# A change to a kernel

A Trainium2 kernel in raw Bass. Each change is traced through the code before it is run; then its result is given, and at the end why.

## The kernel

This version passes the check below.

~~~python
import concourse.bass as bass
from concourse import mybir
from contextlib import ExitStack
F32 = mybir.dt.float32
I32 = mybir.dt.int32
U32 = mybir.dt.uint32
ALU = mybir.AluOpType
ACT = mybir.ActivationFunctionType
AX = mybir.AxisListType
P = 128
EPS = 1e-5
TINY = 1e-18
RSQRT_BITS = 1597463007.0
RSQRT_STEPS = 3
def gnn_moe_kernel(nc, x, adj, gnn_w, gnn_b, gate_w, gate_b, w1, b1, w2, b2, gamma, beta, out):
    N, D = x.shape
    E, _, F = w1.shape
    FT = F // P
    K = 2
    TB = 4
    ROWS = TB * P
    GROUPS = N // ROWS
    JC = 1024
    CHUNKS = N // JC
    RING = 4
    PAIRS = JC // (2 * P)
    PPG = CHUNKS * PAIRS
    WSLOTS = 2
    HALF = TB // 2
    REGION = N + P
    TILES = K * N // P + E
    SPARE = E * REGION
    U = 4
    assert TILES % U == 0
    adj_v = adj.rearrange("(g b p) j -> p g b j", b=TB, p=P)
    out_v = out.rearrange("(g b p) d -> p g b d", b=TB, p=P)
    x_v = x.rearrange("(t p) d -> p t d", p=P)
    rows_in = nc.dram_tensor("rows_in", [SPARE + E * P, D], F32).ap()
    rows_out = nc.dram_tensor("rows_out", [TILES * P, D], F32).ap()
    results_v = rows_out.rearrange("(n u p) d -> p n u d", u=U, p=P)
    ctx = ExitStack()
    with ctx:
        def sb(name, shape, dt=F32):
            return ctx.enter_context(nc.sbuf_tensor(name, shape, dt))
        def sem(name):
            return ctx.enter_context(nc.semaphore(name))
        chunk = sb("chunk", [P, RING, TB, JC])
        wT = sb("wT", [P, WSLOTS, 2 * ROWS])
        msg = sb("msg", [P, N // P, D])
        xs = sb("xs", [P, N // P, D])
        w1s = sb("w1s", [P, E, F])
        w2s = sb("w2s", [P, FT, E, D])
        b1_bc = sb("b1_bc", [P, E, F])
        b2_bc = sb("b2_bc", [P, E, D])
        gws = sb("gws", [P, E])
        wgs = sb("wgs", [P, D])
        bg_bc = sb("bg_bc", [P, D])
        gb_bc = sb("gb_bc", [P, E])
        gamma_bc = sb("gamma_bc", [P, D])
        beta_bc = sb("beta_bc", [P, D])
        ident = sb("ident", [P, P])
        ones = sb("ones", [P, P])
        before = sb("before", [P, P])
        tiny = sb("tiny", [P, 1])
        minus2 = sb("minus2", [P, 1])
        zeros = sb("zeros", [P, D])
        pool_carrier = sb("pool_carrier", [1, 3])
        carrier = sb("carrier", [1, 2])
        iota_e = sb("iota_e", [P, E])
        region0 = sb("region0", [P, E])
        y = sb("y", [P, TB, D])
        yT = sb("yT", [P, ROWS])
        accT = yT
        stats = sb("stats", [P, TB, 6])
        mv = sb("mv", [P, N // P, 2])
        rstd = sb("rstd", [P, N // P])
        var = sb("var", [P, TB])
        nt = sb("nt", [P, TB])
        rs = sb("rs", [P, TB])
        logits = sb("logits", [P, TB, E])
        top8 = sb("top8", [P, TB, 8])
        idx8 = sb("idx8", [P, TB, 8], U32)
        idxf = sb("idxf", [P, TB, K])
        dv = sb("dv", [P, TB])
        ed = sb("ed", [P, TB])
        share = sb("share", [P, N // P, K])
        hot = sb("hot", [P, K, TB, E])
        both = sb("both", [P, TB, E])
        rank = sb("rank", [P, TB, E])
        picked = sb("picked", [P, K, TB, E])
        rowf = sb("rowf", [P, K, TB])
        row_now = sb("row_now", [P, K, TB], I32)
        row_all = sb("row_all", [P, GROUPS, K * TB])
        nexts = sb("nexts", [P, E])
        ends = sb("ends", [1, E], I32)
        count = sb("count", [P, E])
        tiles_of = sb("tiles_of", [P, E])
        tiles_to = [sb(f"tiles_to{i}", [P, E]) for i in range(2)]
        steps128 = sb("steps128", [P, N // P])
        tile_no = sb("tile_no", [1, TILES])
        mv_now = sb("mv_now", [P, TB, 2])
        w_tab = sb("w_tab", [1, TILES], I32)
        r_tab = sb("r_tab", [1, TILES], I32)
        ring = chunk[:, :, :, :].rearrange("p r b j -> p (r b j)")
        rin = ring[:, 0:U * D].rearrange("p (u d) -> p u d", u=U)
        rT = ring[:, 512:512 + U * P].rearrange("p (u d) -> p u d", u=U)
        hs = ring[:, 1024:1024 + U * F].rearrange("p (u f) -> p u f", u=U)
        hT = ring[:, 2048:2048 + U * F].rearrange("p (u f) -> p u f", u=U)
        ro = ring[:, 3072:3072 + U * D].rearrange("p (u d) -> p u d", u=U)
        back = [ring[:, 4096 + i * 1024:5120 + i * 1024].rearrange("p (k d) -> p k d", k=K * TB) for i in range(2)]
        zs = [ring[:, i:i + ROWS].rearrange("p (b d) -> p b d", b=TB) for i in (6144, 8192)]
        fin = [ring[:, 6656 + i * ROWS:6656 + (i + 1) * ROWS].rearrange("p (b d) -> p b d", b=TB) for i in range(2)]
        row_back = [ring[:, 7680 + i * K * TB:7680 + (i + 1) * K * TB].bitcast(I32) for i in range(2)]
        moved = ring[:, 13312:13312 + GROUPS * K * TB * (E - 1)].rearrange("p (r e) -> p r e", e=E - 1)
        move = ring[:, 15360:15360 + GROUPS * K * TB]
        many = ring[0:1, 8192:8192 + TILES * E].rearrange("p (t e) -> p t e", e=E)
        tile_e = ring[0:1, 11264:11264 + TILES]
        tile_s = ring[0:1, 11456:11456 + TILES]
        over = ring[:, 12288:12288 + E * (N // P)].rearrange("p (e k) -> p e k", e=E)
        tp = [ctx.enter_context(nc.psum_tensor(f"tp{i}", [P, 2 * ROWS], F32)) for i in range(2)]
        acc = ctx.enter_context(nc.psum_tensor("acc", [P, ROWS], F32))
        sp_ = [ctx.enter_context(nc.psum_tensor(f"spare{i}", [P, ROWS], F32)) for i in range(2)]
        misc = ctx.enter_context(nc.psum_tensor("misc", [P, ROWS], F32))
        bank_x = [tp[0][:, 0:ROWS], tp[1][:, 0:ROWS], acc[:, :], sp_[0][:, :]]
        bank_y = [tp[0][:, ROWS:2 * ROWS], tp[1][:, ROWS:2 * ROWS], misc[:, :], sp_[1][:, :]]
        loaded = [sem(f"chunk_loaded{i}") for i in range(RING)]
        weights_in = sem("weights_in")
        x_in = sem("x_in")
        masked = sem("masked")
        logged = sem("logged")
        inverted = sem("inverted")
        squared = sem("squared")
        turned = sem("turned")
        weighted = sem("weighted")
        added = sem("added")
        accT_out = sem("accT_out")
        blank = sem("blank")
        zeros_ok = sem("zeros_ok")
        const_ok = sem("const_ok")
        vec = sem("vector_step")
        ln_ready = sem("ln_ready")
        misc_full = sem("misc_full")
        misc_read = sem("misc_read")
        hot_ready = sem("hot_ready")
        diff_ready = sem("diff_ready")
        exp_ready = sem("exp_ready")
        rows_ready = sem("rows_ready")
        carried = sem("carried")
        scattered = sem("scattered")
        y_free = sem("y_free")
        table_ready = sem("table_ready")
        spare_zero = sem("spare_zero")
        padded = sem("padded")
        all_in = sem("all_in")
        rin_full = [sem(f"rin_full{u}") for u in range(U)]
        rin_turned = sem("rin_turned")
        rT_ready = sem("rT_ready")
        hid_full = sem("hid_full")
        hs_ready = sem("hs_ready")
        hid_turned = sem("hid_turned")
        hT_ready = sem("hT_ready")
        o_full = sem("o_full")
        ro_ready = sem("ro_ready")
        ro_out = sem("ro_out")
        ro_free = sem("ro_free")
        idx_ready = sem("idx_ready")
        back_in = [sem(f"back_in{i}") for i in range(2)]
        fin_ready = sem("fin_ready")
        fin_free = sem("fin_free")
        stored = [sem(f"stored{i}") for i in range(2)]
        block = ctx.enter_context(nc.Block())
        W_DMAS = 9
        POOL_CONSTS = 8
        CONSTS = POOL_CONSTS + 2
        MISC = 4
        SETUP_MISC = 2
        def row(t):
            return t.rearrange("(a d) -> a d", a=1).partition_broadcast(P)
        @block.sync
        def _(sp):
            sp.dma_start(xs[:, :, :], x_v).then_inc(x_in, 16)
            def load(g, c):
                sp.dma_start(chunk[:, c % RING, :, :],
                             adj_v[:, g, :, c * JC:(c + 1) * JC]).then_inc(loaded[c % RING], 16)
            sp.dma_start(wgs[:, :], gnn_w).then_inc(x_in, 16)
            sp.dma_start(bg_bc[:, :], row(gnn_b)).then_inc(x_in, 16)
            for c in range(RING):
                load(0, c)
            for dst, src in ((gws[:, :], gate_w),
                             (gb_bc[:, :], row(gate_b)),
                             (w1s[:, :, :], w1.rearrange("e h f -> h e f")),
                             (w2s[:, 0, :, :], w2[:, 0:P, :].rearrange("e f h -> f e h")),
                             (w2s[:, 1, :, :], w2[:, P:2 * P, :].rearrange("e f h -> f e h")),
                             (b1_bc[:, :, :].rearrange("p e f -> p (e f)"), row(b1.rearrange("e f -> (e f)"))),
                             (b2_bc[:, :, :].rearrange("p e d -> p (e d)"), row(b2.rearrange("e d -> (e d)"))),
                             (gamma_bc[:, :], row(gamma)),
                             (beta_bc[:, :], row(beta))):
                sp.dma_start(dst, src).then_inc(weights_in, 16)
            def group(g, last):
                for c in range(CHUNKS):
                    if last and c + RING >= CHUNKS:
                        break
                    sp.wait_ge(turned, (g * CHUNKS + c + 1) * PAIRS)
                    n = c + RING
                    load(g + n // CHUNKS, n % CHUNKS)
            with sp.Fori(0, GROUPS - 1) as g:
                group(g, False)
            group(GROUPS - 1, True)
            sp.wait_ge(table_ready, 1)
            sp.wait_ge(all_in, 1)
            with sp.Fori(0, TILES // U) as n:
                for u in range(U):
                    r = sp.value_load(r_tab[0:1, bass.ds(n * U + u, 1)], min_val=0, max_val=SPARE + (E - 1) * P)
                    sp.wait_ge(rin_turned, n * U + u + 1)
                    sp.dma_start(rin[:, u, :], rows_in[bass.ds(r, P), :]).then_inc(rin_full[u], 16)
            sp.sem_inc(fin_free, 2)
            with sp.Fori(0, GROUPS // 2) as n:
                for i in range(2):
                    sp.wait_ge(fin_ready, 2 * n + i + 1)
                    sp.dma_start(out_v[:, 2 * n + i, :, :], fin[i]).then_inc(stored[i], 16)
                for i in range(2):
                    sp.wait_ge(stored[i], (n + 1) * 16)
                    sp.sem_inc(fin_free, 1)
            for i in range(2):
                sp.wait_ge(stored[i], GROUPS // 2 * 16)
        @block.gpsimd
        def _(pool):
            pool.memset(ident[:, :], 0.0).then_inc(blank, 1)
            pool.memset(before[:, :], 1.0).then_inc(blank, 1)
            pool.memset(ones[:, :], 1.0).then_inc(const_ok, 1)
            pool.memset(tiny[:, :], TINY).then_inc(const_ok, 1)
            pool.memset(zeros[:, :], 0.0).then_inc(zeros_ok, 1)
            pool.memset(pool_carrier[:, :], 0.0).then_inc(zeros_ok, 1)
            pool.iota(iota_e[:, :], pattern=[[1, E]], base=0, channel_multiplier=0,
                      allow_small_or_imprecise_dtypes=True).then_inc(const_ok, 1)
            pool.iota(region0[:, :], pattern=[[REGION, E]], base=0, channel_multiplier=0,
                      allow_small_or_imprecise_dtypes=True).then_inc(const_ok, 1)
            pool.iota(steps128[:, :], pattern=[[P, N // P]], base=0, channel_multiplier=0,
                      allow_small_or_imprecise_dtypes=True).then_inc(const_ok, 1)
            pool.iota(tile_no[:, :], pattern=[[1, TILES]], base=0, channel_multiplier=0,
                      allow_small_or_imprecise_dtypes=True).then_inc(const_ok, 1)
            pool.wait_ge(blank, 2)
            pool.affine_select(out=ident[:, :], in_=ident[:, :], compare_op=ALU.not_equal, fill=1.0,
                               base=0, pattern=[[-1, P]], channel_multiplier=1).then_inc(const_ok, 1)
            pool.affine_select(out=before[:, :], in_=before[:, :], compare_op=ALU.is_gt, fill=0.0,
                               base=0, pattern=[[1, P]], channel_multiplier=-1).then_inc(const_ok, 1)
            pool.wait_ge(zeros_ok, 2)
            for e in range(E):
                pool.dma_start(rows_in[SPARE + e * P:SPARE + (e + 1) * P, :], zeros[:, :]).then_inc(spare_zero, 16)
            def carry():
                pool.tensor_tensor(pool_carrier[0:1, 0:1], pool_carrier[0:1, 1:2], pool_carrier[0:1, 2:3],
                                   ALU.mult).then_inc(carried, 1)
            pool.sem_inc(y_free, 1)
            pool.sem_inc(carried, 1)
            with pool.Fori(0, GROUPS) as g:
                pool.wait_ge(carried, g + 1)
                pool.wait_ge(rows_ready, g + 1)
                carry()
                for k in range(K):
                    for b in range(TB):
                        pool.indirect_dma_start(
                            rows_in, bass.IndirectOffsetOnAxis(row_now[:, k, b:b + 1].bitcast(U32), 0),
                            y[:, b, :], None).then_inc(scattered, 16)
                pool.wait_ge(scattered, (g + 1) * K * TB * 16)
                pool.sem_inc(y_free, 1)
            pool.wait_ge(table_ready, 1)
            with pool.Fori(0, E) as e:
                end = pool.value_load(ends[0:1, bass.ds(e, 1)], min_val=0, max_val=SPARE - P)
                pool.dma_start(rows_in[bass.ds(end, P), :], zeros[:, :]).then_inc(padded, 16)
            pool.wait_ge(padded, E * 16)
            pool.wait_ge(spare_zero, E * 16)
            pool.sem_inc(all_in, 1)
            pool.sem_inc(ro_free, 1)
            with pool.Fori(0, TILES // U) as n:
                pool.wait_ge(ro_ready, (n + 1) * U)
                pool.dma_start(results_v[:, bass.ds(n, 1), :, :].rearrange("p a u d -> p (a u) d"),
                               ro).then_inc(ro_out, 16)
                pool.wait_ge(ro_out, (n + 1) * 16)
                pool.sem_inc(ro_free, 1)
            with pool.Fori(0, GROUPS // 2) as n:
                for i in range(2):
                    pool.wait_ge(carried, GROUPS + 2 * n + i + 1)
                    pool.wait_ge(idx_ready, 2 * n + i + 1)
                    carry()
                    for kb in range(K * TB):
                        pool.indirect_dma_start(
                            back[i][:, kb, :], None, rows_out,
                            bass.IndirectOffsetOnAxis(row_back[i][:, kb:kb + 1].bitcast(U32), 0)).then_inc(back_in[i], 16)
        @block.scalar
        def _(act):
            act.preload_act_table_set("natural_log_exp_and_others")
            act.sem_inc(weighted, 2)
            act.wait_ge(const_ok, CONSTS)
            def half(c, hb):
                return chunk[:, c % RING, hb * HALF:(hb + 1) * HALF, :]
            def log_half(g, c, hb):
                act.wait_ge(masked, (g * CHUNKS + c) * 2 + hb + 1)
                act.activation(half(c, hb), half(c, hb), ACT.Ln, bias=tiny[:, 0:1]).then_inc(logged, 1)
            def invert_half(g, c, hb):
                act.wait_ge(logged, (g * CHUNKS + c) * 2 + hb + 1)
                act.activation(half(c, hb), half(c, hb), ACT.Exp, scale=-1.0).then_inc(inverted, 1)
            def weigh(g, m):
                act.wait_ge(turned, g * PPG + m + 1)
                act.wait_ge(added, g * PPG + m + 1)
                act.activation(wT[:, m % WSLOTS, :], tp[m % 2][:, :], ACT.Exp, bias=minus2[:, 0:1],
                               scale=-2.0).then_inc(weighted, 1)
            def soften(g):
                act.wait_ge(diff_ready, g + 1)
                act.activation(ed[:, :], dv[:, :], ACT.Exp).then_inc(exp_ready, 1)
            def group(g, gate, last):
                for m in range(PPG):
                    c, k = divmod(m, PAIRS)
                    weigh(g, m)
                    n = c + 2
                    if not (last and n >= CHUNKS):
                        (log_half if k < 2 else invert_half)(g + n // CHUNKS, n % CHUNKS, k % 2)
                    if gate and m == 9:
                        soften(g - 1)
            for c in range(2):
                for hb in range(2):
                    log_half(0, c, hb)
                for hb in range(2):
                    invert_half(0, c, hb)
            group(0, False, False)
            with act.Fori(1, GROUPS - 1) as g:
                group(g, True, False)
            group(GROUPS - 1, True, True)
            soften(GROUPS - 1)
            with act.Fori(0, TILES // U) as n:
                for u in range(U):
                    act.wait_ge(rin_turned, U + n * U + u + 1)
                    act.activation(rT[:, u, :], bank_x[u][:, 0:P], ACT.Copy).then_inc(rT_ready, 1)
                for u in range(U):
                    act.wait_ge(hid_turned, n * U + u + 1)
                    act.activation(hT[:, u, :], bank_x[u][:, P:P + F], ACT.Relu).then_inc(hT_ready, 1)
        @block.vector
        def _(dve):
            steps = [0]
            def plain_next():
                dve.tensor_copy(carrier[0:1, 1:2], carrier[0:1, 0:1])
            def link(ins, base, plain=False):
                steps[0] += 1
                ins.then_inc(vec, 1)
                dve.wait_ge(vec, base + steps[0])
                if plain:
                    plain_next()
            def half(c, hb):
                return chunk[:, c % RING, hb * HALF:(hb + 1) * HALF, :]
            def mask_half(g, c, hb):
                if hb == 0:
                    dve.wait_ge(loaded[c % RING], (g * (CHUNKS // RING) + c // RING + 1) * 16)
                dve.scalar_tensor_tensor(out=half(c, hb), in0=half(c, hb), scalar=1.0, in1=half(c, hb),
                                         op0=ALU.is_lt, op1=ALU.mult).then_inc(masked, 1)
            def square_half(g, c, hb):
                dve.wait_ge(inverted, (g * CHUNKS + c) * 2 + hb + 1)
                dve.scalar_tensor_tensor(out=half(c, hb), in0=half(c, hb), scalar=2.0, in1=half(c, hb),
                                         op0=ALU.subtract, op1=ALU.mult).then_inc(squared, 1)
            def rows_norm(src, dst, base, last_inc=None):
                plain_next()
                for b in range(TB):
                    ins = dve.bn_stats(stats[:, b, :], src[:, b, :])
                link(ins, base, plain=True)
                for b in range(TB):
                    ins = dve.bn_aggr(mv_now[:, b, :], stats[:, b, :])
                link(ins, base)
                link(dve.tensor_scalar(var[:, :], mv_now[:, :, 1], EPS, None, ALU.add), base)
                link(dve.tensor_scalar(rs[:, :].bitcast(I32), var[:, :].bitcast(I32), -0.5, RSQRT_BITS,
                                       ALU.mult, ALU.add), base)
                for _ in range(RSQRT_STEPS):
                    link(dve.tensor_tensor(nt[:, :], rs[:, :], rs[:, :], ALU.mult), base)
                    link(dve.tensor_tensor(nt[:, :], nt[:, :], var[:, :], ALU.mult), base)
                    link(dve.tensor_scalar(nt[:, :], nt[:, :], -0.5, 1.5, ALU.mult, ALU.add), base)
                    link(dve.tensor_tensor(rs[:, :], rs[:, :], nt[:, :], ALU.mult), base)
                ins = normalise(src, dst, mv_now, rs)
                if last_inc is None:
                    link(ins, base)
                else:
                    ins.then_inc(last_inc, 1)
            def normalise(src, dst, mvs, rss):
                for b in range(TB):
                    ins = dve.tensor_scalar(dst[:, b, :], src[:, b, :], mvs[:, b, 0:1], rss[:, b:b + 1],
                                            ALU.subtract, ALU.mult)
                return ins
            def blocks(t, g):
                return t[:, bass.ds(g * TB, TB), :] if len(t.shape) == 3 else t[:, bass.ds(g * TB, TB)]
            dve.memset(minus2[:, :], -2.0).then_inc(const_ok, 1)
            dve.memset(carrier[:, :], 0.0).then_inc(const_ok, 1)
            dve.wait_ge(const_ok, CONSTS)
            for hb in range(2):
                mask_half(0, 0, hb)
            dve.sem_inc(misc_read, 1)
            dve.wait_ge(x_in, 3 * 16)
            NORM_STEPS = 4 + 4 * RSQRT_STEPS
            with dve.Fori(0, GROUPS) as g:
                base = g * NORM_STEPS
                steps[0] = 0
                rows_norm(blocks(xs, g), y, base, ln_ready)
                dve.wait_ge(misc_full, g * SETUP_MISC + 1)
                dve.tensor_copy(yT[:, :], misc[:, :]).then_inc(misc_read, 1)
                dve.wait_ge(misc_full, g * SETUP_MISC + 2)
                dve.tensor_tensor(blocks(msg, g), misc[:, :].rearrange("p (b d) -> p b d", b=TB),
                                  bg_bc[:, :].unsqueeze(1).to_broadcast([P, TB, D]), ALU.add).then_inc(misc_read, 1)
            for c in range(1, 3):
                for hb in range(2):
                    mask_half(0, c, hb)
            for hb in range(2):
                square_half(0, 0, hb)
            dve.wait_ge(weights_in, W_DMAS * 16)
            SETUP_ALL = GROUPS * NORM_STEPS
            GATE_STEPS = 10
            dve.tensor_copy(nexts[:, :], region0[:, :]).then_inc(vec, 1)
            dve.wait_ge(vec, SETUP_ALL + 1)
            def spread(t, shape):
                return t.to_broadcast(shape)
            def gate_sum(g):
                dve.wait_ge(added, (g + 1) * PPG + WSLOTS)
                dve.tensor_copy(accT[:, :], acc[:, :]).then_inc(accT_out, 1)
            def gate_base(g):
                return SETUP_ALL + 1 + g * (NORM_STEPS + GATE_STEPS)
            def gate_rows(g):
                base = gate_base(g)
                steps[0] = 0
                dve.wait_ge(misc_full, SETUP_MISC * GROUPS + g * MISC + 1)
                dve.tensor_tensor(blocks(xs, g), misc[:, :].rearrange("p (b d) -> p b d", b=TB),
                                  blocks(xs, g), ALU.add).then_inc(misc_read, 1)
                dve.wait_ge(misc_read, 1 + SETUP_MISC * GROUPS + g * MISC + 1)
                dve.wait_ge(y_free, g + 1)
                rows_norm(blocks(xs, g), y, base, ln_ready)
                dve.tensor_copy(blocks(mv, g), mv_now[:, :, :])
                dve.tensor_copy(blocks(rstd, g), rs[:, :])
            def gate_turn(g):
                dve.wait_ge(misc_full, SETUP_MISC * GROUPS + g * MISC + 2)
                dve.tensor_copy(yT[:, :], misc[:, :]).then_inc(misc_read, 1)
            def gate_choose(g):
                base = gate_base(g)
                results = SETUP_MISC * GROUPS + g * MISC
                dve.wait_ge(misc_full, results + 3)
                dve.tensor_tensor(logits[:, :, :], misc[:, 0:TB * E].rearrange("p (b e) -> p b e", b=TB),
                                  gb_bc[:, :].unsqueeze(1).to_broadcast([P, TB, E]), ALU.add).then_inc(misc_read, 1)
                dve.wait_ge(misc_read, 1 + results + 3)
                plain_next()
                for b in range(TB):
                    ins = dve.max(top8[:, b, :], logits[:, b, :])
                link(ins, base, plain=True)
                for b in range(TB):
                    ins = dve.max_index(idx8[:, b, :], top8[:, b, :], logits[:, b, :])
                link(ins, base)
                dve.tensor_tensor(dv[:, :], top8[:, :, 1], top8[:, :, 0], ALU.subtract).then_inc(diff_ready, 1)
                link(dve.tensor_copy(idxf[:, :, :], idx8[:, :, 0:K]), base)
                for k in range(K):
                    ins = dve.tensor_tensor(hot[:, k, :, :], iota_e[:, :].unsqueeze(1).to_broadcast([P, TB, E]),
                                            idxf[:, :, k:k + 1].to_broadcast([P, TB, E]), ALU.is_equal)
                link(ins, base)
                dve.tensor_tensor(both[:, :, :], hot[:, 0, :, :], hot[:, 1, :, :], ALU.add).then_inc(hot_ready, 1)
            def gate_place(g):
                base = gate_base(g)
                dve.wait_ge(misc_full, SETUP_MISC * GROUPS + g * MISC + 4)
                dve.tensor_tensor(rank[:, :, :], misc[:, 0:TB * E].rearrange("p (b e) -> p b e", b=TB),
                                  nexts[:, :].unsqueeze(1).to_broadcast([P, TB, E]), ALU.add).then_inc(vec, 1)
                steps[0] += 1
                dve.wait_ge(vec, base + steps[0])
                dve.tensor_tensor(nexts[:, :], misc[:, TB * E:(TB + 1) * E], nexts[:, :], ALU.add).then_inc(misc_read, 1)
                link(dve.tensor_tensor(picked[:, :, :, :], hot[:, :, :, :],
                                       rank[:, :, :].unsqueeze(1).to_broadcast([P, K, TB, E]), ALU.mult), base)
                link(dve.reduce_sum(rowf[:, :, :], picked[:, :, :, :], AX.X), base)
                dve.tensor_copy(row_all[:, bass.ds(g, 1), :].rearrange("p a k -> p (a k)"),
                                rowf[:, :, :].rearrange("p k b -> p (k b)"))
                dve.tensor_copy(row_now[:, :, :], rowf[:, :, :]).then_inc(rows_ready, 1)
                dve.wait_ge(exp_ready, g + 1)
                link(dve.tensor_scalar(dv[:, :], ed[:, :], 1.0, None, ALU.add), base)
                link(dve.reciprocal(dv[:, :], dv[:, :]), base)
                mine = blocks(share, g)
                dve.tensor_copy(mine[:, :, 0], dv[:, :])
                link(dve.tensor_tensor(mine[:, :, 1], ed[:, :], dv[:, :], ALU.mult), base)
            def group(g, gate, last):
                if gate:
                    gate_sum(g - 1)
                for m in range(PPG):
                    c, k = divmod(m, PAIRS)
                    n = c + (1 if k < 2 else 3)
                    if not (last and n >= CHUNKS):
                        (square_half if k < 2 else mask_half)(g + n // CHUNKS, n % CHUNKS, k % 2)
                    if gate and m == 2:
                        gate_rows(g - 1)
                    if gate and m == 5:
                        gate_turn(g - 1)
                    if gate and m == 7:
                        gate_choose(g - 1)
                    if gate and m == 11:
                        gate_place(g - 1)
                        assert steps[0] == NORM_STEPS + GATE_STEPS
            group(0, False, False)
            with dve.Fori(1, GROUPS - 1) as g:
                group(g, True, False)
            group(GROUPS - 1, True, True)
            g = GROUPS - 1
            gate_sum(g)
            gate_rows(g)
            gate_turn(g)
            gate_choose(g)
            gate_place(g)
            base = gate_base(GROUPS)
            steps[0] = 0
            link(dve.tensor_copy(ends[:, :], nexts[0:1, :]), base)
            link(dve.tensor_tensor(count[:, :], nexts[:, :], region0[:, :], ALU.subtract), base)
            NB = N // P
            link(dve.tensor_tensor(over, count[:, :].unsqueeze(2).to_broadcast([P, E, NB]),
                                   steps128[:, :].unsqueeze(1).to_broadcast([P, E, NB]), ALU.is_gt), base)
            link(dve.reduce_sum(tiles_of[:, :], over, AX.X), base)
            upto, step = tiles_of, 1
            while step < E:
                to = tiles_to[0] if upto is not tiles_to[0] else tiles_to[1]
                dve.tensor_copy(to[:, 0:step], upto[:, 0:step])
                link(dve.tensor_tensor(to[:, step:E], upto[:, step:E], upto[:, 0:E - step], ALU.add), base)
                upto, step = to, 2 * step
            link(dve.tensor_tensor(many, upto[0:1, :].unsqueeze(1).to_broadcast([1, TILES, E]),
                                   tile_no[:, :].unsqueeze(2).to_broadcast([1, TILES, E]), ALU.is_le), base)
            link(dve.reduce_sum(tile_e, many, AX.X), base)
            link(dve.tensor_tensor(many, many, tiles_of[0:1, :].unsqueeze(1).to_broadcast([1, TILES, E]), ALU.mult), base)
            link(dve.reduce_sum(tile_s, many, AX.X), base)
            link(dve.tensor_tensor(tile_s, tile_no[:, :], tile_s, ALU.subtract), base)
            link(dve.tensor_scalar(w_tab[:, :], tile_e, float(E - 1), None, ALU.min), base)
            link(dve.tensor_scalar(tile_e, tile_e, float(REGION), None, ALU.mult), base)
            dve.scalar_tensor_tensor(out=r_tab[:, :], in0=tile_s, scalar=float(P), in1=tile_e,
                                     op0=ALU.mult, op1=ALU.add).then_inc(table_ready, 1)
            dve.wait_ge(table_ready, 1)
            link(dve.tensor_scalar(tiles_of[:, :], tiles_of[:, :], float(P), -float(REGION), ALU.mult, ALU.add), base)
            rows_flat = row_all[:, :, :].rearrange("p g k -> p (g k)")
            wide = [P, GROUPS * K * TB, E - 1]
            link(dve.tensor_tensor(moved, rows_flat.unsqueeze(2).to_broadcast(wide),
                                   region0[:, 1:E].unsqueeze(1).to_broadcast(wide), ALU.is_ge), base)
            link(dve.tensor_tensor(moved, moved, tiles_of[:, 0:E - 1].unsqueeze(1).to_broadcast(wide), ALU.mult), base)
            link(dve.reduce_sum(move, moved, AX.X), base)
            link(dve.tensor_tensor(rows_flat, rows_flat, move, ALU.add), base)
            with dve.Fori(0, TILES // U) as n:
                for u in range(U):
                    e = dve.value_load(w_tab[0:1, bass.ds(n * U + u, 1)], min_val=0, max_val=E - 1)
                    dve.wait_ge(hid_full, n * U + u + 1)
                    dve.tensor_tensor(hs[:, u, :], bank_y[u][:, P:P + F],
                                      b1_bc[:, bass.ds(e, 1), :].rearrange("p a f -> p (a f)"), ALU.add).then_inc(hs_ready, 1)
                for u in range(U):
                    e = dve.value_load(w_tab[0:1, bass.ds(n * U + u, 1)], min_val=0, max_val=E - 1)
                    dve.wait_ge(o_full, n * U + u + 1)
                    if u == 0:
                        dve.wait_ge(ro_free, n + 1)
                    dve.tensor_tensor(ro[:, u, :], bank_y[u][:, 0:D],
                                      b2_bc[:, bass.ds(e, 1), :].rearrange("p a d -> p (a d)"), ALU.add).then_inc(ro_ready, 1)
            dve.wait_ge(ro_free, TILES // U + 1)
            for i in range(2):
                dve.tensor_copy(row_back[i], row_all[:, i, :]).then_inc(idx_ready, 1)
            LIST_STEPS = steps[0]
            LAST_STEPS = NORM_STEPS + 6
            def last_stage(g, i, n, more):
                lbase = base + LIST_STEPS + g * LAST_STEPS
                steps[0] = 0
                z = zs[i]
                link(normalise(blocks(xs, g), z, blocks(mv, g), blocks(rstd, g)), lbase)
                dve.wait_ge(back_in[i], (n + 1) * K * TB * 16)
                mine = blocks(share, g)
                for k in range(K):
                    for b in range(TB):
                        ins = dve.scalar_tensor_tensor(out=z[:, b, :], in0=back[i][:, k * TB + b, :],
                                                       scalar=mine[:, b, k:k + 1], in1=z[:, b, :],
                                                       op0=ALU.mult, op1=ALU.add)
                    link(ins, lbase)
                if more:
                    dve.tensor_copy(row_back[i], row_all[:, bass.ds(g + 2, 1), :].rearrange("p a k -> p (a k)")).then_inc(idx_ready, 1)
                rows_norm(z, z, lbase)
                link(dve.tensor_tensor(z, z, gamma_bc[:, :].unsqueeze(1).to_broadcast([P, TB, D]), ALU.mult), lbase)
                link(dve.tensor_tensor(z, z, beta_bc[:, :].unsqueeze(1).to_broadcast([P, TB, D]), ALU.add), lbase)
                assert steps[0] == LAST_STEPS
                dve.wait_ge(fin_free, g + 1)
                dve.tensor_tensor(fin[i], z, blocks(xs, g), ALU.add).then_inc(fin_ready, 1)
            with dve.Fori(0, GROUPS // 2 - 1) as n:
                for i in range(2):
                    last_stage(2 * n + i, i, n, True)
            for i in range(2):
                last_stage(GROUPS - 2 + i, i, GROUPS // 2 - 1, False)
        @block.tensor
        def _(pe):
            pe.sem_inc(added, WSLOTS)
            pe.wait_ge(const_ok, CONSTS)
            pe.wait_ge(x_in, 3 * 16)
            def turn_rows():
                for b in range(TB):
                    ins = pe.transpose(misc[:, b * P:(b + 1) * P], y[:, b, :], ident[:, :])
                ins.then_inc(misc_full, 1)
            with pe.Fori(0, GROUPS) as g:
                pe.wait_ge(ln_ready, g + 1)
                turn_rows()
                pe.wait_ge(misc_read, 1 + g * SETUP_MISC + 1)
                for b in range(TB):
                    ins = pe.matmul(misc[:, b * D:(b + 1) * D], yT[:, b * P:(b + 1) * P], wgs[:, :],
                                    start=True, stop=True)
                ins.then_inc(misc_full, 1)
                pe.wait_ge(misc_read, 1 + g * SETUP_MISC + 2)
            def gate_sum(g):
                pe.wait_ge(misc_read, 1 + SETUP_MISC * GROUPS + g * MISC)
                for b in range(TB):
                    ins = pe.transpose(misc[:, b * P:(b + 1) * P], accT[:, b * P:(b + 1) * P], ident[:, :])
                ins.then_inc(misc_full, 1)
            def gate_turn(g):
                pe.wait_ge(ln_ready, GROUPS + g + 1)
                turn_rows()
            def gate_logits(g):
                pe.wait_ge(misc_read, 1 + SETUP_MISC * GROUPS + g * MISC + 2)
                for b in range(TB):
                    ins = pe.matmul(misc[:, b * E:(b + 1) * E], yT[:, b * P:(b + 1) * P], gws[:, :],
                                    start=True, stop=True)
                ins.then_inc(misc_full, 1)
            def gate_ranks(g):
                pe.wait_ge(hot_ready, g + 1)
                flat = both[:, :, :].rearrange("p b e -> p (b e)")
                pe.matmul(misc[:, 0:TB * E], before[:, :], flat, start=True, stop=False, skip_group_check=True)
                for d in range(1, TB):
                    pe.matmul(misc[:, d * E:TB * E], ones[:, :], flat[:, 0:(TB - d) * E], start=False,
                              stop=(d == TB - 1), skip_group_check=True)
                for b in range(TB):
                    ins = pe.matmul(misc[:, TB * E:(TB + 1) * E], ones[:, :], flat[:, b * E:(b + 1) * E],
                                    start=(b == 0), stop=(b == TB - 1), skip_group_check=True)
                ins.then_inc(misc_full, 1)
            def group(g, gate, last):
                def products(m):
                    pe.wait_ge(weighted, g * PPG + m + 1 + 2)
                    if gate and m == 0:
                        pe.wait_ge(accT_out, g)
                    for k in range(2):
                        n = 2 * m + k
                        ins = pe.matmul(acc[:, :], msg[:, n, :], wT[:, m % WSLOTS, k * ROWS:(k + 1) * ROWS],
                                        start=(n == 0), stop=(n == 2 * PPG - 1))
                    ins.then_inc(added, 1)
                for m in range(PPG):
                    c, k = divmod(m, PAIRS)
                    if k == 0:
                        pe.wait_ge(squared, (g * CHUNKS + c + 1) * 2)
                    pe.wait_ge(weighted, g * PPG + m + 1)
                    for t in range(2):
                        for b in range(TB):
                            j = (2 * k + t) * P
                            ins = pe.transpose(tp[m % 2][:, t * ROWS + b * P:t * ROWS + (b + 1) * P],
                                               chunk[:, c % RING, b, j:j + P], ident[:, :])
                    ins.then_inc(turned, 1)
                    if m:
                        products(m - 1)
                    if gate and m == 1:
                        gate_sum(g - 1)
                    if gate and m == 4:
                        gate_turn(g - 1)
                    if gate and m == 6:
                        gate_logits(g - 1)
                    if gate and m == 10:
                        gate_ranks(g - 1)
                products(PPG - 1)
            pe.wait_ge(weights_in, W_DMAS * 16)
            group(0, False, False)
            with pe.Fori(1, GROUPS - 1) as g:
                group(g, True, False)
            g = GROUPS - 1
            group(g, True, True)
            pe.wait_ge(accT_out, GROUPS)
            gate_sum(g)
            gate_turn(g)
            gate_logits(g)
            gate_ranks(g)
            pe.sem_inc(rin_turned, U)
            pe.wait_ge(misc_read, 1 + SETUP_MISC * GROUPS + GROUPS * MISC)
            pe.wait_ge(table_ready, 1)
            with pe.Fori(0, TILES // U) as n:
                for u in range(U):
                    pe.wait_ge(rin_full[u], (n + 1) * 16)
                    pe.transpose(bank_x[u][:, 0:P], rin[:, u, :], ident[:, :]).then_inc(rin_turned, 1)
                for u in range(U):
                    e = pe.value_load(w_tab[0:1, bass.ds(n * U + u, 1)], min_val=0, max_val=E - 1)
                    pe.wait_ge(rT_ready, n * U + u + 1)
                    pe.matmul(bank_y[u][:, P:P + F], rT[:, u, :],
                              w1s[:, bass.ds(e, 1), :].rearrange("p a f -> p (a f)"),
                              start=True, stop=True).then_inc(hid_full, 1)
                for u in range(U):
                    pe.wait_ge(hs_ready, n * U + u + 1)
                    for t in range(FT):
                        ins = pe.transpose(bank_x[u][:, P + t * P:P + (t + 1) * P], hs[:, u, t * P:(t + 1) * P],
                                           ident[:, :])
                    ins.then_inc(hid_turned, 1)
                for u in range(U):
                    e = pe.value_load(w_tab[0:1, bass.ds(n * U + u, 1)], min_val=0, max_val=E - 1)
                    pe.wait_ge(hT_ready, n * U + u + 1)
                    for t in range(FT):
                        ins = pe.matmul(bank_y[u][:, 0:D], hT[:, u, t * P:(t + 1) * P],
                                        w2s[:, t, bass.ds(e, 1), :].rearrange("p a d -> p (a d)"),
                                        start=(t == 0), stop=(t == FT - 1))
                    ins.then_inc(o_full, 1)
                pe.wait_ge(ro_ready, (n + 1) * U)
_INS = ['x', 'adj', 'L0_gnn_W', 'L0_gnn_B', 'L0_ffn_gate_w', 'L0_ffn_gate_b', 'L0_ffn_w1', 'L0_ffn_b1',
        'L0_ffn_w2', 'L0_ffn_b2', 'L0_ffn_gamma', 'L0_ffn_beta']
_OUTS = [((8192, 128), 'float32')]
def kernel(**inputs):
    import numpy as _np
    import concourse.bacc as _bacc
    from concourse import mybir as _mybir
    from concourse.bass_utils import run_bass_kernel_spmd as _run
    nc = _bacc.Bacc("TRN2", target_bir_lowering=False, num_devices=1)
    arrays, args = {}, []
    for name in _INS:
        a = _np.ascontiguousarray(inputs[name])
        arrays[f"in_{name}_dram"] = a
        args.append(nc.dram_tensor(f"in_{name}_dram", a.shape, _mybir.dt.from_np(a.dtype), kind="ExternalInput").ap())
    for i, (shape, dtype) in enumerate(_OUTS):
        dt = _mybir.dt.from_np(_np.dtype(dtype))
        args.append(nc.dram_tensor(f"out_{i}_dram", shape, dt, kind="ExternalOutput").ap())
    gnn_moe_kernel(nc, *args)
    r = _run(nc, [arrays], core_ids=[0])
    got = tuple(r.results[0][f"out_{i}_dram"] for i in range(len(_OUTS)))
    return got[0]
~~~

## The check

Each version is built for the chip and then run in the instruction-level simulator with its race detector on. The run must end, and the outputs must be finite and agree with the reference within bounds. A version can fail by a data race, a semaphore race, a deadlock, NaN or inf, wrong values, a read of memory that it has not written, or a refusal by the build. The simulator fills memory that was never written with NaN and refuses most reads of bytes that still belong to an earlier tile. The race detector takes semaphore waits and drains, with what follows from them, as order. Queue order serves between TensorE's matmuls and transposes, except in the row-tile case below; on another engine it does not order a compute instruction's write after an earlier compute instruction's read, whatever the distance. It also counts as data races, when nothing orders them, two engines on one PSUM bank and 32-partition quadrant, reads included; two matmuls from different row tiles of one tiling mode into one bank and quadrant; and two Pool instructions in which different Q7 cores both read or both write the same 16 partitions, the cores being counted from each operand's start partition. A wait on an engine's compute instruction covers its earlier compute instructions. Most reads of SBUF or PSUM bytes last written under another tensor's name are refused, padding included.

## Change 1, to the kernel above

~~~diff
--- before.py
+++ after.py
@@ -35,9 +35,11 @@
     adj_v = adj.rearrange("(g b p) j -> p g b j", b=TB, p=P)
     out_v = out.rearrange("(g b p) d -> p g b d", b=TB, p=P)
     x_v = x.rearrange("(t p) d -> p t d", p=P)
+    H = U // 2
+    TURNS = TILES // U
     rows_in = nc.dram_tensor("rows_in", [SPARE + E * P, D], F32).ap()
     rows_out = nc.dram_tensor("rows_out", [TILES * P, D], F32).ap()
-    results_v = rows_out.rearrange("(n u p) d -> p n u d", u=U, p=P)
+    results_v = rows_out.rearrange("(n u p) d -> p n u d", u=H, p=P)
     ctx = ExitStack()
     with ctx:
         def sb(name, shape, dt=F32):
@@ -161,7 +163,7 @@
         hT_ready = sem("hT_ready")
         o_full = sem("o_full")
         ro_ready = sem("ro_ready")
-        ro_out = sem("ro_out")
+        ro_out = [sem(f"ro_out{h}") for h in range(2)]
         ro_free = sem("ro_free")
         idx_ready = sem("idx_ready")
         back_in = [sem(f"back_in{i}") for i in range(2)]
@@ -270,13 +272,14 @@
             pool.wait_ge(padded, E * 16)
             pool.wait_ge(spare_zero, E * 16)
             pool.sem_inc(all_in, 1)
-            pool.sem_inc(ro_free, 1)
-            with pool.Fori(0, TILES // U) as n:
-                pool.wait_ge(ro_ready, (n + 1) * U)
-                pool.dma_start(results_v[:, bass.ds(n, 1), :, :].rearrange("p a u d -> p (a u) d"),
-                               ro).then_inc(ro_out, 16)
-                pool.wait_ge(ro_out, (n + 1) * 16)
-                pool.sem_inc(ro_free, 1)
+            pool.sem_inc(ro_free, 2)
+            with pool.Fori(0, TURNS) as n:
+                for h in range(2):
+                    pool.wait_ge(ro_ready, n * U + (h + 1) * H)
+                    pool.dma_start(results_v[:, bass.ds(2 * n + h, 1), :, :].rearrange("p a u d -> p (a u) d"),
+                                   ro[:, h * H:(h + 1) * H, :]).then_inc(ro_out[h], 16)
+                    pool.wait_ge(ro_out[h], (n + 1) * 16)
+                    pool.sem_inc(ro_free, 1)
             with pool.Fori(0, GROUPS // 2) as n:
                 for i in range(2):
                     pool.wait_ge(carried, GROUPS + 2 * n + i + 1)
@@ -326,13 +329,26 @@
                 group(g, True, False)
             group(GROUPS - 1, True, True)
             soften(GROUPS - 1)
-            with act.Fori(0, TILES // U) as n:
-                for u in range(U):
-                    act.wait_ge(rin_turned, U + n * U + u + 1)
+            def copy_rows(n, h):
+                for i in range(H):
+                    u = (h % 2) * H + i
+                    act.wait_ge(rin_turned, U + n * U + h * H + i + 1)
                     act.activation(rT[:, u, :], bank_x[u][:, 0:P], ACT.Copy).then_inc(rT_ready, 1)
-                for u in range(U):
-                    act.wait_ge(hid_turned, n * U + u + 1)
+            def relu_hidden(n, h):
+                for i in range(H):
+                    u = (h % 2) * H + i
+                    act.wait_ge(hid_turned, n * U + h * H + i + 1)
                     act.activation(hT[:, u, :], bank_x[u][:, P:P + F], ACT.Relu).then_inc(hT_ready, 1)
+            def step(n, last):
+                copy_rows(n, 1)
+                relu_hidden(n, 0)
+                if not last:
+                    copy_rows(n, 2)
+                relu_hidden(n, 1)
+            copy_rows(0, 0)
+            with act.Fori(0, TURNS - 1) as n:
+                step(n, False)
+            step(TURNS - 1, True)
         @block.vector
         def _(dve):
             steps = [0]
@@ -391,15 +407,21 @@
             dve.sem_inc(misc_read, 1)
             dve.wait_ge(x_in, 3 * 16)
             NORM_STEPS = 4 + 4 * RSQRT_STEPS
-            with dve.Fori(0, GROUPS) as g:
-                base = g * NORM_STEPS
+            def norm_group(g):
                 steps[0] = 0
-                rows_norm(blocks(xs, g), y, base, ln_ready)
+                rows_norm(blocks(xs, g), y, g * NORM_STEPS, ln_ready)
+            def keep_group(g, more):
                 dve.wait_ge(misc_full, g * SETUP_MISC + 1)
                 dve.tensor_copy(yT[:, :], misc[:, :]).then_inc(misc_read, 1)
+                if more:
+                    norm_group(g + 1)
                 dve.wait_ge(misc_full, g * SETUP_MISC + 2)
                 dve.tensor_tensor(blocks(msg, g), misc[:, :].rearrange("p (b d) -> p b d", b=TB),
                                   bg_bc[:, :].unsqueeze(1).to_broadcast([P, TB, D]), ALU.add).then_inc(misc_read, 1)
+            norm_group(0)
+            with dve.Fori(0, GROUPS - 1) as g:
+                keep_group(g, True)
+            keep_group(GROUPS - 1, False)
             for c in range(1, 3):
                 for hb in range(2):
                     mask_half(0, c, hb)
@@ -532,20 +554,35 @@
             link(dve.tensor_tensor(moved, moved, tiles_of[:, 0:E - 1].unsqueeze(1).to_broadcast(wide), ALU.mult), base)
             link(dve.reduce_sum(move, moved, AX.X), base)
             link(dve.tensor_tensor(rows_flat, rows_flat, move, ALU.add), base)
-            with dve.Fori(0, TILES // U) as n:
-                for u in range(U):
-                    e = dve.value_load(w_tab[0:1, bass.ds(n * U + u, 1)], min_val=0, max_val=E - 1)
-                    dve.wait_ge(hid_full, n * U + u + 1)
+            def expert_of(n, h, i):
+                return dve.value_load(w_tab[0:1, bass.ds(n * U + h * H + i, 1)], min_val=0, max_val=E - 1)
+            def bias_hidden(n, h):
+                for i in range(H):
+                    u = (h % 2) * H + i
+                    e = expert_of(n, h, i)
+                    dve.wait_ge(hid_full, n * U + h * H + i + 1)
                     dve.tensor_tensor(hs[:, u, :], bank_y[u][:, P:P + F],
                                       b1_bc[:, bass.ds(e, 1), :].rearrange("p a f -> p (a f)"), ALU.add).then_inc(hs_ready, 1)
-                for u in range(U):
-                    e = dve.value_load(w_tab[0:1, bass.ds(n * U + u, 1)], min_val=0, max_val=E - 1)
-                    dve.wait_ge(o_full, n * U + u + 1)
-                    if u == 0:
-                        dve.wait_ge(ro_free, n + 1)
+            def bias_output(n, h):
+                for i in range(H):
+                    u = (h % 2) * H + i
+                    e = expert_of(n, h, i)
+                    dve.wait_ge(o_full, n * U + h * H + i + 1)
+                    if i == 0:
+                        dve.wait_ge(ro_free, 2 * n + h + 1)
                     dve.tensor_tensor(ro[:, u, :], bank_y[u][:, 0:D],
                                       b2_bc[:, bass.ds(e, 1), :].rearrange("p a d -> p (a d)"), ALU.add).then_inc(ro_ready, 1)
-            dve.wait_ge(ro_free, TILES // U + 1)
+            def step(n, first):
+                bias_hidden(n, 0)
+                if not first:
+                    bias_output(n, -1)
+                bias_hidden(n, 1)
+                bias_output(n, 0)
+            step(0, True)
+            with dve.Fori(1, TURNS) as n:
+                step(n, False)
+            bias_output(TURNS, -1)
+            dve.wait_ge(ro_free, 2 * TURNS + 2)
             for i in range(2):
                 dve.tensor_copy(row_back[i], row_all[:, i, :]).then_inc(idx_ready, 1)
             LIST_STEPS = steps[0]
@@ -665,31 +702,59 @@
             pe.sem_inc(rin_turned, U)
             pe.wait_ge(misc_read, 1 + SETUP_MISC * GROUPS + GROUPS * MISC)
             pe.wait_ge(table_ready, 1)
-            with pe.Fori(0, TILES // U) as n:
-                for u in range(U):
-                    pe.wait_ge(rin_full[u], (n + 1) * 16)
+            def expert_of(n, h, i):
+                return pe.value_load(w_tab[0:1, bass.ds(n * U + h * H + i, 1)], min_val=0, max_val=E - 1)
+            def turn_tile(n, h):
+                for i in range(H):
+                    u = (h % 2) * H + i
+                    pe.wait_ge(rin_full[u], (n + 1 + h // 2) * 16)
                     pe.transpose(bank_x[u][:, 0:P], rin[:, u, :], ident[:, :]).then_inc(rin_turned, 1)
-                for u in range(U):
-                    e = pe.value_load(w_tab[0:1, bass.ds(n * U + u, 1)], min_val=0, max_val=E - 1)
-                    pe.wait_ge(rT_ready, n * U + u + 1)
+            def hidden(n, h):
+                for i in range(H):
+                    u = (h % 2) * H + i
+                    e = expert_of(n, h, i)
+                    pe.wait_ge(rT_ready, n * U + h * H + i + 1)
                     pe.matmul(bank_y[u][:, P:P + F], rT[:, u, :],
                               w1s[:, bass.ds(e, 1), :].rearrange("p a f -> p (a f)"),
                               start=True, stop=True).then_inc(hid_full, 1)
-                for u in range(U):
-                    pe.wait_ge(hs_ready, n * U + u + 1)
+            def turn_hidden(n, h):
+                for i in range(H):
+                    u = (h % 2) * H + i
+                    pe.wait_ge(hs_ready, n * U + h * H + i + 1)
                     for t in range(FT):
                         ins = pe.transpose(bank_x[u][:, P + t * P:P + (t + 1) * P], hs[:, u, t * P:(t + 1) * P],
                                            ident[:, :])
                     ins.then_inc(hid_turned, 1)
-                for u in range(U):
-                    e = pe.value_load(w_tab[0:1, bass.ds(n * U + u, 1)], min_val=0, max_val=E - 1)
-                    pe.wait_ge(hT_ready, n * U + u + 1)
+            def output(n, h, first=False):
+                if not first:
+                    pe.wait_ge(ro_ready, n * U + h * H + H - U)
+                for i in range(H):
+                    u = (h % 2) * H + i
+                    e = expert_of(n, h, i)
+                    pe.wait_ge(hT_ready, n * U + h * H + i + 1)
                     for t in range(FT):
                         ins = pe.matmul(bank_y[u][:, 0:D], hT[:, u, t * P:(t + 1) * P],
                                         w2s[:, t, bass.ds(e, 1), :].rearrange("p a d -> p (a d)"),
                                         start=(t == 0), stop=(t == FT - 1))
                     ins.then_inc(o_full, 1)
-                pe.wait_ge(ro_ready, (n + 1) * U)
+            def step(n, kind):
+                hidden(n, 0)
+                turn_tile(n, 1)
+                if kind != "first":
+                    output(n, -1, kind == "second")
+                turn_hidden(n, 0)
+                hidden(n, 1)
+                if kind != "last":
+                    turn_tile(n, 2)
+                output(n, 0, kind == "first")
+                turn_hidden(n, 1)
+            turn_tile(0, 0)
+            step(0, "first")
+            step(1, "second")
+            with pe.Fori(2, TURNS - 1) as n:
+                step(n, "middle")
+            step(TURNS - 1, "last")
+            output(TURNS, -1)
 _INS = ['x', 'adj', 'L0_gnn_W', 'L0_gnn_B', 'L0_ffn_gate_w', 'L0_ffn_gate_b', 'L0_ffn_w1', 'L0_ffn_b1',
         'L0_ffn_w2', 'L0_ffn_b2', 'L0_ffn_gamma', 'L0_ffn_beta']
 _OUTS = [((8192, 128), 'float32')]
~~~

### Trace

1. Hunks in order.
- Header: adds `H = U // 2` = 2 and `TURNS`; `results_v` groups by `u=H`. N = 8192 and D = 128 follow from `_OUTS`. E and F come from the inputs; the two `w2s` loads imply FT = 2. TILES = 128 + E.
- `ro_out` becomes two semaphores.
- Pool: `ro_free` starts at 2; `ro` is stored per half.
- ACT: `copy_rows` and `relu_hidden` interleave by half on `bank_x`, `rT`, `hT`.
- DVE setup: `norm_group(g + 1)` moves between the two `misc` reads; touches `y`, `yT`, `misc`, `ln_ready`, `vec`.
- DVE experts: `bias_hidden` and `bias_output` interleave on `bank_y`, `hs`, `ro`, `ro_free`.
- PE experts: software pipeline on `bank_x`, `bank_y`; the trailing `ro_ready` wait is removed and one is added in `output`.

2. Notation. Half number j = 2n + h holds tiles t = 2j + i, slots u = 0,1 for even j and 2,3 for odd j. In Python `-1 % 2` = 1, so h = -1 uses slots 2,3 and h = 2 uses slots 0,1. Orders per step:
- PE: T(0), then Hd(2n), T(2n+1), O(2n-1), TH(2n), Hd(2n+1), T(2n+2), O(2n), TH(2n+1).
- ACT: C(0), then C(2n+1), R(2n), C(2n+2), R(2n+1).
- DVE: BH(2n), BO(2n-1), BH(2n+1), BO(2n).
In general PE runs Hd(j), T(j+1), O(j-1), TH(j); ACT runs C(j+1), R(j); DVE runs BH(j), BO(j-1). Each producer increments in tile order, so every count t + 1 names tile t.

3. DVE setup. Is `y` overwritten while PE transposes it? `norm_group(g + 1)` follows `dve.wait_ge(misc_full, g * SETUP_MISC + 1)`, which the last transpose of `turn_rows` increments, so the reads of `y` are complete. Does PE overwrite `misc` early? PE ends trip g with `pe.wait_ge(misc_read, 1 + g * SETUP_MISC + 2)` before `turn_rows` of g + 1. For g = 0: copy gives `misc_read` 2, the matmuls run, DVE normalises group 1, the add gives 3, PE proceeds. `yT` of g + 1 is written after `misc_full` 2g + 3, after the matmuls that read it. `mv_now`, `rs`, `stats` are rewritten in the next norm, after the wait on `misc_full`, which follows `ln_ready` from the last `normalise`. `vec` base is still g·16, 16 norms in total, so `SETUP_ALL` holds. Closed.

4. Banks. `tp[i]` is 1024 fp32, two banks by the 2 KiB bank of the Trainium skill, "PSUM — Partial Sum Buffer". The eight entries of `bank_x` and `bank_y` are eight different banks, so collisions arise only within one slot, between half j and half j ± 2.

5. `bank_x[u]`: the sequence is T(j) write, C(j) read, TH(j) write, R(j) read, T(j+2) write.
- C(j) waits `rin_turned` ≥ U + t + 1.
- TH(j) waits `hs_ready`, which follows Hd(j), which waited `rT_ready` from C(j).
- R(j) waits `hid_turned`.
- Suspicion: does T(j+2) collide with R(j)? PE order is O(j), TH(j+1), Hd(j+2) for the tail of one round, and T(j+2) sits in the round Hd(j+1), T(j+2), O(j), TH(j+1). So T(j+2) comes before O(j), and O(j)'s `hT_ready` wait does not protect it.
- What precedes T(j+2)? Hd(j+1) waits `rT_ready` for C(j+1). ACT order is C(j+1), R(j), C(j+2). C(j+1) comes before R(j), so that wait does not cover R(j).

6. The suspicion with numbers, step(0, "first"). PE: T(0), Hd(0), T(1), TH(0), Hd(1), T(2), O(0), TH(1). ACT: C(0), C(1), R(0), C(2), R(1).
- TH(0) writes `bank_x[0][:, 128:384]` and raises `hid_turned` to 1, then `bank_x[1]` and 2.
- R(0) waits `hid_turned` ≥ 1 and reads `bank_x[0][:, P:P + F]`, all 128 partitions.
- Hd(1) is `hidden(0, 1)`: waits `rT_ready` ≥ 3 and 4, met by C(1), the ACT instructions before R(0).
- T(2) is `turn_tile(0, 2)`: u = 0,1; its only wait is `pe.wait_ge(rin_full[u], (n + 1 + h // 2) * 16)` = 32. It writes `bank_x[0][:, 0:P]`.
- Does `rin_full` carry order from R(0)? SP issues that load after `sp.wait_ge(rin_turned, n * U + u + 1)` = 5 for n = 1, u = 0, which is T(0)'s first transpose. Nothing from ACT is in that chain.
- Other PE waits before T(2): `hs_ready` 1, 2 in TH(0) come from BH(0), which waited `hid_full` from Hd(0), covering only C(0). No `hT_ready` wait precedes it; the first is in `output(0, 0, True)`, after `turn_tile(0, 2)`.
- Converse order: does R(0) wait for T(2)? It waits only `hid_turned` 1, 2; `rin_turned` ≥ 9 is waited by C(2), after R(0).
So the PE write of columns 0:128 and the ACT read of columns 128:384 of `tp[0]`'s first bank are unordered. The same skill page states that two engines on one bank and quadrant collide even at disjoint columns, and the check counts this as a data race. The earlier version closed this through the `hT_ready` waits of the output matmuls that preceded the next trip's transposes. It recurs in every step: for n = 5, T(11) against R(9) and T(12) against R(10).

7. `bank_y[u]`: Hd(j) write, BH(j) read, O(j) write, BO(j) read, Hd(j+2) write.
- O(j) waits `hT_ready`, after R(j), TH(j), BH(j). Ordered.
- Hd(j+2) against BO(j): PE order is Hd(j+1), T(j+2), O(j), TH(j+1), Hd(j+2). TH(j+1) waits `hs_ready` for BH(j+1). DVE order is BH(j+1), BO(j), so BO(j) is not covered. The `ro_ready` wait in O(j) is 2j + 2 - 4, covering BO(j-2) only.
- Numbers: `hidden(1, 0)` = Hd(2) writes `bank_y[0][:, 128:384]` after `rT_ready` ≥ 5; BO(0) reads `bank_y[0][:, 0:128]` after `o_full` ≥ 1. C(2) carries no DVE order past BH(0). This is a second bank conflict, left by the removed `pe.wait_ge(ro_ready, (n + 1) * U)`, met just after the first.

8. Deadlock? T(j+2) needs a load released by T(j). O(j) needs BO(j-2), which needs `ro_free` ≥ j - 1. BO(j) needs `ro_free` ≥ j + 1: 2 at the start serves j = 0, 1, and j = 2 needs the store of half 0, which waits `ro_ready` ≥ 2. O(1) is called as `output(1, -1, True)` and skips the wait; O(2) waits `ro_ready` ≥ 2. The final total is 2 + 2·TURNS, matching the last wait. No cycle appears.

9. Pool and SBUF. `results_v` index 2n + h holds tiles 2j, 2j + 1 from `ro` slots h·2 onward, so the rows land as before. Each `ro_out[h]` has one DMA in flight. `rT` rewritten by C(j+2) follows T(j+2), after Hd(j) on PE; `hs` rewritten by BH(j+2) follows Hd(j+2), after TH(j); `hT` rewritten by R(j+2) follows TH(j+2), after O(j). Indices stay in range: `bias_output(TURNS, -1)` reads tiles TILES - 2 and TILES - 1.

10. Weighing. The setup change, the counts and the stores close. The run should reach the expert loop, where `turn_tile(0, 2)` writes `bank_x[0]` with no order against `relu_hidden(0, 0)` reading the same bank; `hidden(1, 0)` against `bias_output(0, 0)` follows. Both lack an ordering chain on every schedule. The forecast is a data race by PSUM bank conflict.

Verdict before the run: it fails with a data race (chance of passing: 4 in 100).

### Result

The version failed with a data race.

~~~text
PsumBankConflict: PSUM bank conflict (core 0): PE WRITE(tp0) and the earlier Activation READ(tp0) both use PSUM bank 0, partitions 0-31, and nothing orders them: the earlier instruction is Activation instruction #1045 and engine PE is only synchronized with Activation instructions through #1044.
Prior Instruction I-1172 : ACT Activation wait:S[hid_turned]>=R[Activation_tmp_1169] out=[dt.float32@chunk_set+2048:[[16384, 128], [1, 256]]] in=[dt.float32@tp0_set+128:[[1024, 128], [1, 256]], 0, 1, 0] func=ActivationFunctionType.Relu  update:S[hT_ready]++1
Current Instruction I-4524 :  PE Matmult wait:S[rin_full0]>=32 out=[dt.float32@tp0_set:[[1024, 128], [1, 128]]] in=[dt.float32@ident_set:[[128, 128], [1, 128]], dt.float32@chunk_set:[[16384, 128], [1, 128]]] start_tensor_calc=True stop_tensor_calc=True is_transpose=True tile_size=(128, 128) tile_position=(0, 0)  update:S[rin_turned]++1
~~~

## Trying a fix

Step 6 found this: PE instruction I-4524, `turn_tile(0, 2)` after `rin_full0` 32, meets Activation #1045, `relu_hidden(0, 0)` on `tp0`; PE is covered only through #1044. PE must wait on `hT_ready`. Step 7's `bank_y` twin needs `ro_ready` before `hidden`.

~~~diff
--- before.py
+++ after.py
@@ -705,10 +705,14 @@
             def expert_of(n, h, i):
                 return pe.value_load(w_tab[0:1, bass.ds(n * U + h * H + i, 1)], min_val=0, max_val=E - 1)
-            def turn_tile(n, h):
+            def turn_tile(n, h, first=False):
+                if not first:
+                    pe.wait_ge(hT_ready, n * U + h * H + H - U)
                 for i in range(H):
                     u = (h % 2) * H + i
                     pe.wait_ge(rin_full[u], (n + 1 + h // 2) * 16)
                     pe.transpose(bank_x[u][:, 0:P], rin[:, u, :], ident[:, :]).then_inc(rin_turned, 1)
-            def hidden(n, h):
+            def hidden(n, h, first):
+                if not first:
+                    pe.wait_ge(ro_ready, n * U + h * H + H - U)
                 for i in range(H):
                     u = (h % 2) * H + i
@@ -739,15 +743,15 @@
                     ins.then_inc(o_full, 1)
             def step(n, kind):
-                hidden(n, 0)
-                turn_tile(n, 1)
+                hidden(n, 0, kind == "first")
+                turn_tile(n, 1, kind == "first")
                 if kind != "first":
                     output(n, -1, kind == "second")
                 turn_hidden(n, 0)
-                hidden(n, 1)
+                hidden(n, 1, kind == "first")
                 if kind != "last":
                     turn_tile(n, 2)
                 output(n, 0, kind == "first")
                 turn_hidden(n, 1)
-            turn_tile(0, 0)
+            turn_tile(0, 0, True)
             step(0, "first")
             step(1, "second")
~~~

For half j, both new waits count 2j - 2 tiles: `relu_hidden` and `bias_output` of half j - 2, the last readers of the banks written next. Halves 0 and 1 skip them. The new risk is a deadlock, but each awaited read needs only PE work issued earlier: `turn_hidden` of half j - 2 for one, `output` of half j - 2 for the other. The SBUF reuse orders of step 9 remain, so a pass is likely. Chance of passing: 92 in 100.

The patched version passed the check.

The pass confirms the two waits together; the `ro_ready` half was never tested alone, and nothing was run on a chip. Each wait covers both tiles of a half, slightly more than the first tile needs; that slot's overlap with the second read goes. The `ro_ready` wait in `output` now repeats that of `hidden` and could go. "needs only PE work issued earlier" is false: `bias_output` also waits for `ro_free` from Pool.

## Why change 1 failed

The rule, from the check and the Trainium skill, "PSUM — Partial Sum Buffer": two engines may not use one bank and quadrant unordered, even at disjoint columns. Before the change, the `hT_ready` waits of the output matmuls protected `bank_x`, and the trailing `ro_ready` wait `bank_y`. By that page a chip is harmed too when the accesses overlap: `PSUM_COLLISION`, status 1004, and mostly wrong data for the reader.

The trace in hindsight. Steps 5 and 6 decided it and hold: the missing order is the one that the run reported. Step 2's "every count t + 1 names tile t" is too wide, since `rin_turned` starts at U; steps 5 and 6 count it rightly. Step 4's "only within one slot, between half j and half j ± 2" is too narrow, since the stages of one half share a bank too; step 5 lists them. Step 1 inferred FT = 2 from the two `w2s` loads, the shapes of the inputs being left out; the message's `[1, 256]` settles F = 256. The conflict of step 7 was never reported by a run, since the check stopped earlier; the code bears it out, and the patched version closes it with the `ro_ready` wait in `hidden`.

To carry over. When a TensorE loop is software-pipelined and PSUM banks are reused across trips, list for each write the last ScalarE and VectorE accesses, reads or writes, to the same bank and 32-partition quadrant, whatever their columns, and find the chain of waits that orders each of them before the write. Waits that gave this order as a side effect in the old sequence may now stand after the write.
